# A change to a kernel

A Trainium2 kernel in raw Bass. Each change is traced through the code before it is run; then its result is given, and at the end why.

## The inputs

From the reference program:

~~~python
kernel_name = 'mk_xattn_ffn_d4_seqx_r8_3d7530'
~~~

The reference program's inputs, by name, type and shape:

~~~text
x: float32 [64, 64, 128]
ctx_1024: float32 [64, 64, 128]
L0_xattn_Wq: float32 [128, 128]
L0_xattn_bq: float32 [128]
L0_xattn_Wk: float32 [128, 128]
L0_xattn_bk: float32 [128]
L0_xattn_Wv: float32 [128, 128]
L0_xattn_bv: float32 [128]
L0_xattn_Wo: float32 [128, 128]
L0_xattn_bo: float32 [128]
L0_ffn_router_w: float32 [8, 128]
L0_ffn_expert_w1: float32 [8, 512, 128]
L0_ffn_expert_b1: float32 [8, 512]
L0_ffn_expert_w2: float32 [8, 128, 512]
L0_ffn_expert_b2: float32 [8, 128]
L1_xattn_Wq: float32 [128, 128]
L1_xattn_bq: float32 [128]
L1_xattn_Wk: float32 [128, 128]
L1_xattn_bk: float32 [128]
L1_xattn_Wv: float32 [128, 128]
L1_xattn_bv: float32 [128]
L1_xattn_Wo: float32 [128, 128]
L1_xattn_bo: float32 [128]
L1_ffn_router_w: float32 [16, 128]
L1_ffn_router_b: float32 [16]
L1_ffn_w1: float32 [16, 128, 512]
L1_ffn_b1: float32 [16, 512]
L1_ffn_w2: float32 [16, 512, 128]
L1_ffn_b2: float32 [16, 128]
L2_xattn_igate_w: float32 [8, 384]
L2_xattn_igate_b: float32 [8]
L2_xattn_fgate_w: float32 [8, 384]
L2_xattn_fgate_b: float32 [8]
L2_xattn_out_w: float32 [128]
L2_ffn_Wr: float32 [8, 128]
L2_ffn_W1: float32 [8, 128, 512]
L2_ffn_b1: float32 [8, 512]
L2_ffn_W2: float32 [8, 512, 128]
L2_ffn_b2: float32 [8, 128]
L2_ffn_fw1: float32 [128, 512]
L2_ffn_fb1: float32 [512]
L2_ffn_fw2: float32 [512, 128]
L2_ffn_fb2: float32 [128]
L3_xattn_Wq: float32 [128, 128]
L3_xattn_bq: float32 [128]
L3_xattn_Wk: float32 [128, 128]
L3_xattn_bk: float32 [128]
L3_xattn_Wv: float32 [128, 128]
L3_xattn_bv: float32 [128]
L3_xattn_Wo: float32 [128, 128]
L3_xattn_bo: float32 [128]
L3_ffn_w1: float32 [512, 128]
L3_ffn_conv_w: float32 [512, 1, 3]
L3_ffn_conv_b: float32 [512]
L3_ffn_w2: float32 [128, 512]
~~~

## The kernel

This version passes the check below. Parts that the changes do not touch are left out, as marked.

~~~python
import numpy as np
from contextlib import ExitStack
import concourse.bass as bass
from concourse import mybir
FP32 = mybir.dt.float32
BF16 = mybir.dt.bfloat16
F16 = mybir.dt.float16
I32 = mybir.dt.int32
U32 = mybir.dt.uint32
ALU = mybir.AluOpType
ACT = mybir.ActivationFunctionType
AX = mybir.AxisListType
B, S, C = 64, 64, 128
TOK = B * S
P = 128
TILES = TOK // P
GT = 4
GROUP = GT * P
NG = TILES // GT
# ... lines 20 to 22 left out
FK = FF // P
TOP_K = 2
class Chain:
    def __init__(self, engine, sem):
        self.engine, self.sem, self.n = engine, sem, 0
# ... lines 28 to 30 left out
    def sync(self):
        self.engine.wait_ge(self.sem, self.n)
    def step(self, instruction):
        self.done(instruction)
        self.sync()
class Kit:
    def __init__(self, nc, A, ctx):
        self.nc, self.A = nc, A
        sb = lambda name, shape, dt=FP32: ctx.enter_context(nc.sbuf_tensor(name, shape, dt))
        self.X = sb("residual", [P, TILES, C])
# ... lines 41 to 45 left out
        self.normed = nc.dram_tensor("normed_rows", (TOK, C), FP32, kind="Internal").ap()
        self.expert_out = nc.dram_tensor("expert_rows", (max(m.tiles for m in MOES.values()) * P, C), FP32, kind="Internal").ap()
        self.marks = ctx.enter_context(nc.semaphore("marks"))
        self.minus_half = sb("minus_half", [P, GT])
        self.ident = sb("identity", [P, P])
        self.ones = sb("ones", [P, P])
        self.not_earlier = sb("not_earlier", [P, P])
        self.iota = sb("iota", [P, P])
        self.ones16, self.not_earlier16 = sb("ones16", [P, P], F16), sb("not_earlier16", [P, P], F16)
        self.gate = sb("gate", [P, TOP_K, TILES])
        self.iota_by = sb("iota_by", [P, P, GT * TOP_K], F16)
        self.token_by = sb("token_by", [P, TILES, TOP_K], F16)
# ... lines 58 to 63 stand in the diff
    taken = []
    def clear():
        if taken:
            nc.clear_and_free_semaphores(taken)
            nc.all_engine_barrier()
    stack.callback(clear)
    def sem(name):
        taken.append(nc.alloc_semaphore(name=f"{tag}_{name}"))
        return taken[-1]
# ... lines 73 to 76 left out
def pipelined(engine, steps, count, step, loop_from, loop_to):
    assert (loop_to - loop_from) % 2 == 0
    def plain(a, b):
        for n in range(a, b):
            step(n, n % 2, lambda i: 0 <= i < count, lambda i, k: i >= k)
    plain(steps[0], loop_from)
    with engine.Fori(0, (loop_to - loop_from) // 2) as m:
        for u in range(2):
            step(m * 2 + (loop_from + u), (loop_from + u) % 2, lambda i: True, lambda i, k: True)
    plain(loop_to, steps[1])
class Inputs:
    def __init__(self, kit, sem):
        self.kit, self.ident_in, self.loaded = kit, sem("ident_in"), sem("loaded")
        self.x_in = [sem(f"x_in{g}") for g in range(NG)]
# ... lines 91 to 94 left out
    def load_constants(self, sp):
        kit, A = self.kit, self.kit.A
        sp.dma_start(kit.not_earlier[:, :], A["not_earlier"]).then_inc(self.loaded, 16)
        sp.dma_start(kit.ones[:, :], A["ones"]).then_inc(self.loaded, 16)
        sp.dma_start(kit.iota[:, :], A["iota"].to_broadcast([P, P])).then_inc(self.loaded, 16)
        sp.dma_start(kit.token[:, :], A["token"]).then_inc(self.loaded, 16)
    def lay_out(self, pool):
        kit, nc = self.kit, self.kit.nc
        pool.wait_ge(self.loaded, 64)
        nc.gpsimd.tensor_copy(kit.ones16[:, :], kit.ones[:, :])
        nc.gpsimd.tensor_copy(kit.not_earlier16[:, :], kit.not_earlier[:, :])
        nc.gpsimd.tensor_copy(kit.iota_by[:, :, :], kit.iota[:, :].unsqueeze(2).to_broadcast([P, P, GT * TOP_K]))
        nc.gpsimd.tensor_scalar(kit.token_by[:, :, :], kit.token[:, :].unsqueeze(2).to_broadcast([P, TILES, TOP_K]), float(-TOK // 2), None, ALU.add)
class Fetched:
    RING = 2 * GT
    def __init__(self, kit, tag, sb, sem):
        self.kit, self.nc, self.rows_there = kit, kit.nc, MOES[tag].tiles * P
# ... lines 112 to 123 left out
        X = self.kit.X
# ... lines 125 to 134 left out
def mha(kit, tag, experts=None, ahead=None, ternary=None):
    nc, A = kit.nc, kit.A
    H, DH = 16, C // 16
    HH, HP, VW = H // 2, H // 2, 2 * DH + 2
    NB, V_RING, PARTS = GROUP // S, 3, 4
# ... lines 140 to 142 left out
    with ExitStack() as st:
        sb, ps, sem = scoped(nc, st, tag)
        W = {n: sb(n, [C, C]) for n in ("Wq", "Wk", "Wv", "Wo")}
        bias = {n: sb(n, [C, 1]) for n in ("bq", "bk", "bv")}
        bo = sb("bo", [P, C])
        cT = [sb(f"cT{i}", [C, GROUP]) for i in range(2)]
        stats, mv, var, rstd, shift = sb("stats", [P, GT, 6]), sb("mv", [P, GT, 2]), sb("var", [P, GT]), sb("rstd", [P, GT]), sb("shift", [P, GT])
        xn, xnT = sb("xn", [P, GT, C]), sb("xnT", [C, GROUP])
        QT, KT = [sb(f"QT{i}", [C, GROUP]) for i in range(2)], [sb(f"KT{i}", [C, GROUP]) for i in range(2)]
        Km, V2 = [sb(f"Km{i}", [C, HH, GROUP]) for i in range(2)], sb("V2", [P, V_RING * NB, HP, VW])
        D, PT = [sb(f"D{i}", [P, H * S]) for i in range(2)], [sb(f"PT{i}", [P, H * S]) for i in range(2)]
# ... lines 154 to 157 left out
        p_j, p_t, p_o, p_y = (ps(n, [P, 512]) for n in ("p_j", "p_t", "p_o", "p_y"))
        k_in, rest_in, v_blank = sem("k_in"), sem("rest_in"), sem("v_blank")
        keys_blank, first_keys_in = [sem(f"keys_blank{i}") for i in range(2)], sem("first_keys_in")
        ctx_in, keys_in = [sem(f"ctx_in{i}") for i in range(2)], [sem(f"keys_in{i}") for i in range(2)]
        dve, var_ready, rstd_ready, shift_ready, xn_ready, xT_ps, xnT_ready, q_ps, qT_ready, k_ps, kT_ready, v_ps, v_ready, bo_added = (
            sem(n) for n in "dve var_ready rstd_ready shift_ready xn_ready xT_ps xnT_ready q_ps qT_ready k_ps kT_ready v_ps v_ready bo_added".split())
        s_ps, mx_ready, d_ready, t_ps, pT_ready, o_ps, rs_ready, o_ready, oT_ps, oT_ready, y_ps, y_out, y_added = (
            sem(n) for n in "s_ps mx_ready d_ready t_ps pT_ready o_ps rs_ready o_ready oT_ps oT_ready y_ps y_out y_added".split())
        X = kit.X
# ... lines 167 to 172 left out
        group_at = lambda n, lead: (n + lead) // GT if (n + lead) % GT == 0 and 0 <= (n + lead) // GT < NG else None
# ... lines 174 to 183 left out
        due_keys = lambda n: [g for g in range(NG) if keys_at(g) == n]
        due = lambda n, what: [g for g in range(NG) if rows_at(g)[what] == n]
        due_half = lambda n, what, i: [g for g in range(NG) if rows_at(g)[what][i] == n]
# ... lines 187 to 189 left out
        def _(sp):
# ... lines 191 to 193 left out
            def context(g):
                s = g % 2
                if g >= 2:
                    sp.wait_ge(v_ps, g - 1)
                sp.dma_start(cT[s][:, :], A["ctxT"][:, g * GROUP:(g + 1) * GROUP]).then_inc(ctx_in[s], 16)
            def keys(g):
                s = g % 2
                if g < 2:
                    sp.wait_ge(keys_blank[g], 1)
                sp.wait_ge(kT_ready, g + 1)
                if g >= 2:
                    sp.wait_ge(s_ps, GT * (g - 2) + GT)
                for h in range(BY_POOL if g == 0 else 0, H):
                    own = slice(h * DH, (h + 1) * DH)
                    sp.dma_start(Km[s][own, h % HH, :], KT[s][own, :]).then_inc(keys_in[s], 16)
            context(0)
            sp.dma_start(W["Wk"][:, :], A[f"{tag}_Wk"]).then_inc(k_in, 16)
            sp.dma_start(bias["bk"][:, :], column("bk")).then_inc(k_in, 16)
            if inputs:
                inputs.load_x(sp, range(1, 2))
            context(1)
            if inputs:
                inputs.load_x(sp, range(2, 3))
            for g in range(NG):
# ... lines 218 to 226 left out
            sp.wait_ge(rest_in, 16 * 6)
# ... lines 228 to 230 left out
        def _(pool):
            def roots(g):
                pool.wait_ge(var_ready, g + 1)
                if g >= 1:
                    pool.wait_ge(xn_ready, g)
                nc.gpsimd.tensor_tensor(rstd[:, :], var[:, :], kit.minus_half[:, :], ALU.pow).then_inc(rstd_ready, 1)
            def add_bias(g):
                pool.wait_ge(rest_in, 16 * 6)
                pool.wait_ge(xn_ready, g + 1)
                x = X[:, g * GT:(g + 1) * GT, :]
                nc.gpsimd.tensor_tensor(x, x, bo[:, :].unsqueeze(1).to_broadcast([P, GT, C]), ALU.add).then_inc(bo_added, 1)
            def add_y(j):
                pool.wait_ge(bo_added, j // GT + 1)
                pool.wait_ge(y_out, j + 1)
                nc.gpsimd.tensor_tensor(X[:, j, :], X[:, j, :], ysb[j % 2][:, :], ALU.add).then_inc(y_added, 1)
# ... lines 246 to 248 left out
            for n in range(FIRST, LAST):
# ... lines 250 to 255 left out
                if inputs and n == -GT:
                    pool.wait_ge(kT_ready, 1)
                    pool.wait_ge(keys_blank[0], 1)
                    for h in range(BY_POOL):
                        own = slice(h * DH, (h + 1) * DH)
                        pool.dma_start(Km[0][own, h % HH, :], KT[0][own, :]).then_inc(first_keys_in, 16)
# ... lines 262 to 270 left out
        def _(act):
# ... lines 272 to 286 left out
            def keys(g):
                act.wait_ge(k_ps, g + 1)
                if g >= 2:
                    act.wait_ge(keys_in[g % 2], keys_there(g - 2))
                nc.scalar.activation(KT[g % 2][:, :], p_j[:, :], ACT.Identity, bias=bias["bk"][:, :]).then_inc(kT_ready, 1)
            def values(g):
                if g == 0:
                    act.wait_ge(v_blank, 3)
                act.wait_ge(v_ps, g + 1)
                if g >= V_RING:
                    act.wait_ge(o_ps, GT * (g - V_RING) + GT)
                slots = V2[:, g % V_RING * NB:(g % V_RING + 1) * NB].rearrange("p (t e) i c -> p t e i c", e=2)
                for e in range(2):
                    for a in range(2):
                        ins = nc.scalar.activation(slots[a * S:(a + 1) * S, :, e, :, a * DH:(a + 1) * DH],
                                                   p_j[e * S:(e + 1) * S, :].rearrange("p (t i c) -> p t i c", t=GT, c=2 * DH)[:, :, :, a * DH:(a + 1) * DH], ACT.Copy)
                ins.then_inc(v_ready, 1)
# ... lines 304 to 440 left out
        def _(pe):
# ... lines 442 to 475 left out
                nc.tensor.matmul(p_y[:, P:P + C], OT[:, :], W["Wo"][:, :], start=True, stop=True).then_inc(y_ps, 1)
# ... lines 477 to 490 left out
            def keys(g):
                pe.wait_ge(ctx_in[g % 2], 16 * (g // 2 + 1))
                if g == 1:
                    pe.wait_ge(v_ready, 1)
                if g >= 2:
                    pe.wait_ge(qT_ready, g)
                nc.tensor.matmul(p_j[:, :], W["Wk"][:, :], cT[g % 2][:, :], start=True, stop=True).then_inc(k_ps, 1)
            def values(g):
                if g == 0:
                    pe.wait_ge(rest_in, 16 * 6)
                pe.wait_ge(kT_ready, g + 1)
                for t in range(GT):
                    ins = nc.tensor.matmul(p_j[:, t * C:(t + 1) * C], cT[g % 2][:, t * P:(t + 1) * P], W["Wv"][:, :], start=True, stop=True)
                ins.then_inc(v_ps, 1)
# ... lines 505 to 543 left out
        self.tiles = most + most % 2
# ... lines 545 to 549 left out
def layer(kit, mix, tag):
    with ExitStack() as st:
        sb, _, _ = scoped(kit.nc, st, tag + "_w")
        E = MOES[tag].experts
        kit.W1, kit.W2 = sb("w1", [C, E, FF]), sb("w2", [P, E, FK, C])
        kit.B1, kit.B2 = sb("b1", [P, E, FK]), sb("b2", [P, E, C])
        mix()
        moe(kit, tag)
def load_experts(kit, engine, tag, part=0, parts=1):
    A, E = kit.A, MOES[tag].experts
    some = slice(part * E // parts, (part + 1) * E // parts)
# ... lines 561 to 563 left out
    if part == parts - 1:
# ... lines 565 to 567 left out
        R = MOES[tag].routed
# ... lines 569 to 574 left out
        sb, _, _ = scoped(nc, st, tag)
        r = Route()
        r.top = sb("top", [P, TILES, 8])
        r.values = r.top[:, :, 0:TOP_K]
# ... lines 579 to 591 left out
def route(kit, tag, r):
    nc, A, m = kit.nc, kit.A, MOES[tag]
    E, R, T, Q = m.experts, m.routed, TILES, GT * TOP_K
    with ExitStack() as st:
        sb, ps, sem = scoped(nc, st, tag + "_r")
        iota, ident = kit.iota, kit.ident
# ... lines 598 to 607 left out
        both = sb("both", [P, E, T], F16)
# ... lines 609 to 615 left out
        p_x = [ps(f"p_x{i}", [P, GROUP]) for i in range(2)]
# ... lines 617 to 620 left out
        xn_ready, xT_ps, xT_ready, logits_ps, lg_read, lg_ready, topped, kept, blank = (
# ... lines 622 to 624 left out
        X = kit.X
        block = st.enter_context(nc.Block())
        PART = 2 * GT
        PARTS = T // PART
# ... lines 629 to 632 left out
        group = lambda t, n: t[:, n * GT:(n + 1) * GT, :].rearrange("p t k -> p (t k)")
# ... lines 634 to 640 left out
        def _(pool):
# ... lines 642 to 644 left out
            for q in range(PARTS):
                some = [P, PART, R]
# ... lines 647 to 725 left out
        def _(v):
            c = Chain(v, dve)
            tt, ts = nc.vector.tensor_tensor, nc.vector.tensor_scalar
# ... lines 729 to 742 left out
            for g in range(NG):
                tiles = slice(g * GT, (g + 1) * GT)
# ... lines 745 to 832 left out
            for n in range(NG):
                s = n % 2
                tt(at_tile[s][:, :, :], group(r.slot_tile, n).unsqueeze(1).to_broadcast([P, m.tiles, Q]),
                   kit.iota_by[:, 0:m.tiles, :], ALU.is_equal).then_inc(matched, 1)
                if n >= 2:
                    v.wait_ge(summed, n - 1)
                tt(at_row[s][:, :, :], group(r.slot_row, n).unsqueeze(1).to_broadcast([P, P, Q]), kit.iota_by[:, :, :], ALU.is_equal).then_inc(rows_ready, 1)
                v.wait_ge(matched, n + 1)
                tt(token_at[s][:, :, :], at_tile[s][:, :, :], group(kit.token_by, n).unsqueeze(1).to_broadcast([P, m.tiles, Q]), ALU.mult).then_inc(tokens_ready, 1)
# ... lines 842 to 846 left out
            v.wait_ge(summed, NG)
            nc.vector.tensor_scalar(r.row_token[:, :], p_rows[:, 0:m.tiles], float(TOK // 2), None, ALU.add).then_inc(listed, 1)
            v.wait_ge(te_ps, 1)
            nc.vector.tensor_scalar(r.tile_expert[:, :], p_w[0:1, P:P + m.tiles], float(E - 1), None, ALU.min).then_inc(listed, 1)
            v.wait_ge(listed, 2)
            c.sync()
def gates(kit, tag, r, v, done):
    nc, m = kit.nc, MOES[tag]
    c = Chain(v, done)
    tt, ts = nc.vector.tensor_tensor, nc.vector.tensor_scalar
# ... lines 857 to 881 left out
def run_experts(kit, tag, r):
    nc, m = kit.nc, MOES[tag]
    T, D = m.tiles, 4
    with ExitStack() as st:
        sb, ps, sem = scoped(nc, st, tag + "_e")
# ... lines 887 to 889 left out
        p_x, p_h, p_y = ([ps(f"{n}{i}", [P, 512]) for i in range(2)] for n in ("p_x", "p_h", "p_y"))
        in_done, out_done = [sem(f"in_done{i}") for i in range(D)], [sem(f"out_done{i}") for i in range(D)]
        x_ps, xT_ready, w1_ready, h_ps, hb_ready, g_ready, y_ps, y_ready = (
            sem(n) for n in "x_ps xT_ready w1_ready h_ps hb_ready g_ready y_ps y_ready".split())
# ... lines 894 to 896 left out
        def experts_of(engine, first, n):
            inside = [i for i in range(first, first + n) if 0 <= i < T] if isinstance(first, int) else None
            tiles = r.tile_expert[0:1, bass.ds(first, n)] if inside is None else r.tile_expert[0:1, inside[0]:inside[-1] + 1]
            _, found = nc.values_load_multi_w_load_instructions(
                tiles, engines=[engine.engine], min_val=0, max_val=m.experts - 1,
                skip_runtime_bounds_check_because="a count of experts held to at most the last one when it is made")
            return dict(zip(range(n) if inside is None else [i - first for i in inside], found))
        def run(engine, begin, ahead, n, step):
            starts = range(begin, T + 2, D)
            whole = [b for b in starts if b >= 2 * D and b + D + 2 < T]
            def plain(b):
                expert = experts_of(engine, b + ahead, n) if b + ahead < T and b + ahead + n > 0 else {}
                for u in range(D):
                    step(b + u, (begin + u) % D, expert, u, lambda i: 0 <= i < T, lambda i, k: i >= k)
            for b in starts:
                if b < whole[0]:
                    plain(b)
            with engine.Fori(0, len(whole)) as turn:
                b = turn * D + whole[0]
                expert = experts_of(engine, b + ahead, n)
                for u in range(D):
                    step(b + u, (begin + u) % D, expert, u, lambda i: True, lambda i, k: True)
            for b in starts:
                if b > whole[-1]:
                    plain(b)
# ... lines 922 to 937 left out
        def _(act):
            act.wait_ge(*experts)
            def step(n, s, expert, u, live, after):
                if live(n + 3):
                    if after(n + 3, D):
                        act.wait_ge(h_ps, n)
                    nc.scalar.activation(w1[(s + 3) % D][:, :], kit.W1[:, bass.ds(expert[u], 1), :].squeeze(1), ACT.Copy).then_inc(w1_ready, 1)
                if live(n):
                    act.wait_ge(hb_ready, n + 1)
                    hidden = hT[s][:, :, :].rearrange("p k t -> p (k t)")
                    nc.scalar.activation(hidden, hidden, ACT.Gelu).then_inc(g_ready, 1)
            run(act, -3, 3, D, step)
        @block.vector
        def _(v):
            gates(kit, tag, r, v, gated)
            v.wait_ge(*experts)
            def step(n, s, expert, u, live, after):
                if live(n):
                    v.wait_ge(h_ps, n + 1)
                    if after(n, D):
                        v.wait_ge(y_ps, n - D + 1)
                    nc.vector.tensor_tensor(hT[s][:, :, :], p_h[s % 2][:, :].rearrange("p (k t) -> p k t", t=P),
                                            kit.B1[:, bass.ds(expert[u + 2], 1), :].squeeze(1).unsqueeze(2).to_broadcast([P, FK, P]), ALU.add).then_inc(hb_ready, 1)
                if live(n + 2):
                    v.wait_ge(x_ps, n + 3)
                    if after(n + 2, D):
                        v.wait_ge(h_ps, n - 1)
                    nc.vector.tensor_copy(xT[:, (s + 2) % D, :], p_x[s % 2][:, 0:P]).then_inc(xT_ready, 1)
                if live(n - 2):
                    v.wait_ge(y_ps, n - 1)
                    if after(n - 2, D):
                        v.wait_ge(out_done[(s + 2) % D], (n - s) * 4 + (s // 2) * 16 - 16)
                    nc.vector.tensor_tensor(y[:, (s + 2) % D, :], p_y[s % 2][:, 0:C], kit.B2[:, bass.ds(expert[u], 1), :].squeeze(1), ALU.add).then_inc(y_ready, 1)
            run(v, -2, -2, D + 2, step)
        @block.tensor
        def _(pe):
            pe.wait_ge(*experts)
            def step(n, s, expert, u, live, after):
                if live(n):
                    pe.wait_ge(xT_ready, n + 1)
                    pe.wait_ge(w1_ready, n + 1)
                    if after(n, 2):
                        pe.wait_ge(hb_ready, n - 1)
                    for k in range(FK):
                        ins = nc.tensor.matmul(p_h[s % 2][:, k * P:(k + 1) * P], w1[s][:, k * P:(k + 1) * P], xT[:, s, :], start=True, stop=True)
                    ins.then_inc(h_ps, 1)
                if live(n + 2):
                    pe.wait_ge(in_done[(s + 2) % D], (n - s) * 4 + (s // 2) * 16 + 16)
                    if after(n + 2, 2):
                        pe.wait_ge(xT_ready, n + 1)
                    nc.tensor.transpose(p_x[s % 2][:, 0:P], xin[:, (s + 2) % D, :], kit.ident[:, :]).then_inc(x_ps, 1)
                if live(n - 2):
                    pe.wait_ge(g_ready, n - 1)
                    if after(n - 2, 2):
                        pe.wait_ge(y_ready, n - 3)
                    for k in range(FK):
                        ins = nc.tensor.matmul(p_y[s % 2][:, 0:C], hT[(s + 2) % D][:, k, :], kit.W2[:, bass.ds(expert[u], 1), k, :].squeeze(1),
                                               start=(k == 0), stop=(k == FK - 1))
                    ins.then_inc(y_ps, 1)
            run(pe, -2, -2, D, step)
class Results:
    def __init__(self, kit, tag, sb, sem):
        self.kit, self.nc, self.rows_there = kit, kit.nc, MOES[tag].tiles * P
        self.rows, self.where = ([sb(f"{n}{i}", shape, dt) for i in range(2)] for n, shape, dt in (
# ... lines 1002 to 1006 left out
    def add(self, v, g, s, live):
        nc, X = self.nc, self.kit.X
# ... lines 1009 to 1022 left out
        self.kit.passed(v)
    def fetch(self, pool, g, s, after):
        pool.wait_ge(self.staged, g + 1)
        if after(g, 2):
            pool.wait_ge(self.added, g - 1)
        self.kit.passed(pool)
        for j in range(GT):
            for k in range(TOP_K):
                self.nc.gpsimd.indirect_dma_start(
                    out=self.rows[s][:, j, k, :], out_offset=None, in_=self.kit.expert_out[0:self.rows_there, :],
                    in_offset=bass.IndirectOffsetOnAxis(ap=self.where[s][:, j, k:k + 1], axis=0)).then_inc(self.here[s][j], 16)
# ... lines 1034 to 1040 stand in the diff
        bias = {n: sb(n, [C, 1]) for n in ("bq", "bk", "bv")}
        bo = sb("bo", [P, C])
        cT = [sb(f"cT{i}", [C, GROUP]) for i in range(2)]
# ... lines 1044 to 1050 stand in the diff
        p_v = ps("p_v", [P, 1024])
# ... lines 1052 to 1082 stand in the diff
                results.fetch(pool, g, g, lambda i, k: i >= k)
            def step(n, s, live, after):
                if live(n + 4):
                    results.fetch(pool, n + 4, s, after)
# ... lines 1087 to 1093 stand in the diff
                if isinstance(n, int) and n in LOADS:
                    load_experts(kit, act, ahead, LOADS.index(n), len(LOADS))
                if live(n - 1):
                    act.wait_ge(d_ready, n)
                    nc.scalar.activation(Pm[:, :, :], Pm[:, :, :], ACT.Exp, scale=SCALE).then_inc(e_ready, 1)
                if live(n + 2):
                    act.wait_ge(var_ready, n + 3)
# ... lines 1101 to 1111 stand in the diff
                if live(n - 1):
                    act.wait_ge(t_ps, n)
                    nc.scalar.activation(PT[:, :], p_st[0:S, :], ACT.Copy).then_inc(pT_ready, 1)
                if live(n + 1):
                    act.wait_ge(q_ps, n + 2)
                    if after(n + 1, 2):
                        act.wait_ge(s_ps, n)
                    nc.scalar.activation(QT[t][:, :], p_q[:, :], ACT.Identity, bias=bias["bq"][:, :]).then_inc(qT_ready, 1)
# ... lines 1120 to 1132 stand in the diff
                if live(n - 1):
                    v.wait_ge(s_ps, n)
                    s3 = p_st[:, 0:PAIRS * S].rearrange("p (j k) -> p j k", k=S)
                    nc.vector.tensor_reduce(mx[:, :], s3, AX.X, ALU.max).then_inc(mx_ready, 1)
                    v.wait_ge(mx_ready, n)
                    if after(n - 1, 1):
                        v.wait_ge(t_ps, n - 1)
                    tt(Pm[:, :, :], s3, wide(mx), ALU.subtract).then_inc(d_ready, 1)
                if live(n + 2):
                    results.add(v, n + 2, s, lambda i: live(i))
                    for j in range(GT):
# ... lines 1144 to 1160 stand in the diff
                    v.wait_ge(sums, 2 * n - 1)
                    nc.vector.reciprocal(rs[:, :], su[:, :]).then_inc(sums, 1)
                    v.wait_ge(sums, 2 * n)
                    tt(Pm[:, :, :], Pm[:, :, :], wide(rs), ALU.mult).then_inc(p_ready, 1)
                if live(n - 2):
                    m = n - 2
                    v.wait_ge(a_ps, m + 1)
                    v.wait_ge(y_ps, m + 1)
                    nc.vector.scalar_tensor_tensor(aT[:, :], p_a[:, :], bias["bv"][:, :], xnT[:, group(m)], ALU.add, ALU.add).then_inc(a_ready, 1)
                if live(n + 2):
                    v.wait_ge(std_ready, n + 3)
                    nc.vector.reciprocal(rstd[:, :], std[:, :]).then_inc(rstd_ready, 1)
                    v.wait_ge(rstd_ready, n + 3)
                    if after(n + 2, 2):
                        v.wait_ge(xT_ps, n + 1)
# ... lines 1176 to 1188 stand in the diff
            run(v, step)
        @block.tensor
        def _(pe):
# ... lines 1192 to 1197 stand in the diff
                    pe.wait_ge(qT_ready, n)
# ... lines 1199 to 1250 stand in the diff
                if live(n + 1):
                    pe.wait_ge(xnT_ready, n + 2)
                    if after(n + 1, 1):
                        pe.wait_ge(qT_ready, n + 1)
                    nc.tensor.matmul(p_q[:, :], w["Wq"][:, :], xnT[:, group(n + 1)], start=True, stop=True).then_inc(q_ps, 1)
            run(pe, step)
def mlstm(kit, tag, experts, ahead):
    nc, A = kit.nc, kit.A
    H, DH = 8, 16
    HH, HP = H // 2, H // 2
    VW = 2 * DH + 2
    NB = GROUP // S
# ... lines 1263 to 1269 left out
    RING, PARTS = 8, NG - 2
    with ExitStack() as st:
        sb, ps, sem = scoped(nc, st, tag)
# ... lines 1273 to 1278 left out
        QT, V2 = sb("QT", [C, TOK]), sb("V2", [P, B, HP, VW])
        left, en = [sb(f"left{i}", [P, GROUP]) for i in range(2)], sb("en", [P, HALVES, 2, H, CHUNKS])
        cT, c2 = [sb(f"cT{i}", [C, GROUP]) for i in range(2)], [sb(f"c2_{i}", [P, NB, C]) for i in range(2)]
# ... lines 1282 to 1284 left out
        fg, ig, soft, cs, minus_g, minus_m = (sb(n, [P, CHUNK]) for n in "fg ig soft cs minus_g minus_m".split())
        low = soft
        Km, right = [sb(f"Km{i}", [C, NB, HH, S]) for i in range(2)], [sb(f"right{i}", [P, NB, HH, S]) for i in range(2)]
        D = sb("D", [P, H * S])
# ... lines 1289 to 1292 left out
        p_x, p_g, p_t, p_o = (ps(n, [P, 512]) for n in ("p_x", "p_g", "p_t", "p_o"))
        p_d, p_q = ps("p_d", [P, 1024]), ps("p_q", [P, 1024])
# ... lines 1295 to 1297 left out
        ctxT_in, ctx_in = [sem(f"ctxT_in{i}") for i in range(2)], [sem(f"ctx_in{i}") for i in range(2)]
        keys_in, right_in = [sem(f"keys_in{i}") for i in range(2)], [sem(f"right_in{i}") for i in range(2)]
        stored = sem("stored")
        dve, var_ready, std_ready, shift_ready, xn_ready, xT_ps, qT_ready, v_made, g_ps, kv_done = (
            sem(n) for n in "dve var_ready std_ready shift_ready xn_ready xT_ps qT_ready v_made g_ps kv_done".split())
        fi_ready, abs_ready, exp_ready, log_ready, chained, low_ready, low_ps, en_exp, en_ready = (
            sem(n) for n in "fi_ready abs_ready exp_ready log_ready chained low_ready low_ps en_exp en_ready".split())
        d_ps, s_ps, e_ready, c_ready, t_ps, cT_ready, o_ps, sums_ready, normed, cen_ready, sq_ready, hv_ready, root_ready, hr_ready, scaled, halves_set, last_scaled, y_added = (
            sem(n) for n in "d_ps s_ps e_ready c_ready t_ps cT_ready o_ps sums_ready normed cen_ready sq_ready hv_ready root_ready hr_ready scaled halves_set last_scaled y_added".split())
        X = kit.X
# ... lines 1308 to 1314 left out
        def _(sp):
            col = lambda name: A[name].rearrange("(c a) -> c a", a=1)
            for dst, src in ((gate_w[:, :, :, :], A[f"{tag}_gate_w"]), (ib[:, :], col(f"{tag}_igate_b")), (fb[:, :], col(f"{tag}_fgate_b")),
                             (out_w[:, :], A[f"{tag}_out_w"].rearrange("(a c) -> a c", a=1).to_broadcast([P, C])),
                             (later32[0:S, :], A["later"]), (later32[S:P, :], A["later"])):
                sp.dma_start(dst, src).then_inc(consts_in, 16)
            def context(g):
                s = g % 2
                if g >= 2:
                    sp.wait_ge(kv_done, g - 1)
                sp.dma_start(cT[s][:, :], A["ctxT"][:, g * GROUP:(g + 1) * GROUP]).then_inc(ctxT_in[s], 16)
                if g >= 2:
                    sp.wait_ge(v_made, g - 1)
                for twice in range(2):
                    sp.dma_start(c2[s][twice * S:(twice + 1) * S, :, :],
                                 A["ctx"][g * GROUP:(g + 1) * GROUP, :].rearrange("(b s) c -> s b c", s=S)).then_inc(ctx_in[s], 16)
            def keys(g):
                s = g % 2
                if g >= 2:
                    sp.wait_ge(s_ps, GT * (g - 1))
                for i in range(H):
                    q = slice(i * DH, (i + 1) * DH)
                    sp.dma_start(Km[s][q, :, i % HH, :], A["ctxT"][q, g * GROUP:(g + 1) * GROUP].rearrange("c (b t) -> c b t", t=S)).then_inc(keys_in[s], 16)
# ... lines 1338 to 1357 left out
            for g in range(2):
                context(g)
            for f in range(HALVES):
                sp.dma_start(spread_g[f].rearrange("h j b i t -> (h j b) (i t)"), A["zeros"].to_broadcast([H * CHUNKS * 4, HH * S])).then_inc(blank, 16)
            for g in range(2, NG):
                context(g)
                if 3 <= g <= 4:
                    s = g - 3
                    sp.wait_ge(zeroed, 4 * s + 4)
                    for r in range(2):
                        sp.dma_start(right[s][r * S + HH:r * S + H, :, :, :].rearrange("p b h t -> p b (h t)"),
                                     A["own_head"].unsqueeze(1).to_broadcast([HH, NB, HH * S])).then_inc(right_in[s], 16)
                    keys(s)
# ... lines 1371 to 1374 left out
            for g in range(2, NG):
                keys(g)
# ... lines 1377 to 1381 left out
        def _(pool):
# ... lines 1383 to 1386 left out
            for k in range(NP - 1):
# ... lines 1388 to 1391 left out
                nc.gpsimd.tensor_tensor(h, h, hr[:, k % RING].unsqueeze(2).to_broadcast([P, 2 * H, DH]), ALU.mult).then_inc(scaled, 1)
                pool.wait_ge(scaled, SCALE * k + 2)
                wide = h.rearrange("p (u h) c -> p u (h c)", u=2)
                nc.gpsimd.tensor_tensor(wide, wide, out_w[:, :].unsqueeze(1).to_broadcast([P, 2, C]), ALU.mult).then_inc(scaled, 1)
        @block.scalar
        def _(act):
            act.wait_ge(consts_in, 16 * 6)
            act.wait_ge(set_up, SET_UP)
            def gates(g):
                s = g % 2
                act.wait_ge(ctx_in[s], 32 * (g // 2 + 1))
                for a in range(2):
                    ins = nc.scalar.activation(V2[a * S:(a + 1) * S, g * NB:(g + 1) * NB, :, a * DH:(a + 1) * DH],
# ... lines 1405 to 1413 left out
                ins.then_inc(xn_ready, 1)
                act.wait_ge(xT_ps, g + 1)
                nc.scalar.activation(QT[:, g * GROUP:(g + 1) * GROUP], p_x[:, :], ACT.Copy).then_inc(qT_ready, 1)
            def forget_gates(f):
                q = rows(f)
                act.wait_ge(g_ps, f + 1)
                nc.scalar.activation(fg[q, :], p_g[q, 0:CHUNK], ACT.Identity, bias=fb[q, :]).then_inc(fi_ready, 1)
                nc.scalar.activation(ig[q, :], p_g[q, CHUNK:2 * CHUNK], ACT.Identity, bias=ib[q, :]).then_inc(fi_ready, 1)
# ... lines 1422 to 1424 left out
            def soft_logarithm(f):
                act.wait_ge(exp_ready, f + 1)
                nc.scalar.activation(soft[rows(f), :], soft[rows(f), :], ACT.Ln, bias=1.0).then_inc(log_ready, 1)
            def least(f):
                act.wait_ge(low_ps, f + 1)
                nc.scalar.activation(en[:, f].rearrange("p u h c -> p (u h c)"), p_x[:, 0:2 * ROWS], ACT.Exp).then_inc(en_exp, 1)
# ... lines 1431 to 1446 left out
            def variances(k):
                act.wait_ge(hv_ready, k + 1)
                if k < NP - 1:
                    nc.scalar.activation(hv[:, k % RING], hv[:, k % RING], ACT.Identity, bias=ln_eps[:, :]).then_inc(root_ready, 1)
                else:
                    nc.scalar.activation(hv[:, k % RING], hv[:, k % RING], ACT.Sqrt, bias=ln_eps[:, :]).then_inc(root_ready, 1)
# ... lines 1453 to 1483 left out
        def _(v):
            tt, ts, stt = nc.vector.tensor_tensor, nc.vector.tensor_scalar, nc.vector.scalar_tensor_tensor
# ... lines 1486 to 1635 left out
        def _(pe):
# ... lines 1637 to 1671 left out
            def scores(j):
# ... lines 1673 to 1684 left out
                for b in range(2):
                    for r in range(2):
                        ins = nc.tensor.matmul(at(p_d, b, r), left[g % 2][half(r), (t * 2 + b) * S:(t * 2 + b + 1) * S], right[g % 2][half(r), t * 2 + b], start=False, stop=True,
                                               skip_group_check=True)
# ... lines 1689 to 1695 left out
            def values(j):
                u = j % 2
                pe.wait_ge(cT_ready, j + 1)
                if u == 0 and j >= 2:
                    if j == 2:
                        pe.wait_ge(fi_ready, 2 * HALVES)
                    if j >= 4:
                        pe.wait_ge(normed, NORM * (j // 2 - 2) + 3)
                for i in range(HP):
                    for b in range(2):
                        ins = nc.tensor.matmul(outs(j // 2)[b * S:(b + 1) * S, (u * HP + i) * VW:(u * HP + i + 1) * VW],
                                               CT[u][:, i * P + b * S:i * P + (b + 1) * S], V2[:, 2 * j + b, i, :], start=True, stop=True)
                ins.then_inc(o_ps, 1)
# ... lines 1709 to 1728 left out
class TernaryWeights:
    STEPS, SUMMED, SPLIT = 15, 3, 7
    def __init__(self, kit, tag, q, sb, sem):
        self.kit, self.tag, self.q = kit, tag, q
# ... lines 1733 to 1737 left out
        self.loaded, self.set_up, self.w_ps, self.mean_ready, self.split, self.placed = (sem(f"t_{n}") for n in "loaded set_up w_ps mean_ready split placed".split())
    def load(self, engine):
        A, tag = self.kit.A, self.tag
# ... lines 1741 to 1746 left out
    def ternarise(self, v, n):
        nc, q, wq = self.kit.nc, self.q, self.wq
        tt, ts = nc.vector.tensor_tensor, nc.vector.tensor_scalar
        both = (self.w1[:, :], self.w2[:, :, :].rearrange("p k c -> p (k c)"))
# ... lines 1751 to 1811 left out
        sb, _, _ = scoped(kit.nc, st, ffn)
        q = Quantised(sb)
        mha(kit, attn, experts, ternary=(ffn, q))
        quantised_ffn(kit, ffn, q, out)
def quantised_ffn(kit, tag, q, out):
    nc, A = kit.nc, kit.A
    TAPS, ROUND = q.TAPS, q.ROUND
    with ExitStack() as st:
        sb, ps, sem = scoped(nc, st, tag + "_m")
# ... lines 1821 to 1830 left out
        p_x = [ps(f"p_x{i}", [P, 512]) for i in range(2)]
        p_h = [ps(f"p_h{i}", [P, FF]) for i in range(2)]
        p_t = [ps(f"p_t{i}", [P, 2 * FF], BF16) for i in range(2)]
        p_y = [ps(f"p_y{i}", [P, 512]) for i in range(2)]
        set_up, dve, max_ready, stored = (sem(n) for n in "set_up dve max_ready stored".split())
        sums, var_ready, rstd_ready, shift_ready, xn_ready, scale_ready, rounded, xq_ready, xT_ps, xT_ready = (
            sem(n) for n in "sums var_ready rstd_ready shift_ready xn_ready scale_ready rounded xq_ready xT_ps xT_ready".split())
        h_ps, s_ready, scaled, hq_ready, hT_ps, hT_ready, y_ps, y_added = (
            sem(n) for n in "h_ps s_ready scaled hq_ready hT_ps hT_ready y_ps y_added".split())
        X = kit.X
# ... lines 1841 to 1863 left out
        def _(v):
            tt, ts, stt = nc.vector.tensor_tensor, nc.vector.tensor_scalar, nc.vector.scalar_tensor_tensor
# ... lines 1866 to 1974 left out
        def _(pe):
            def hidden(j):
# ... lines 1977 to 1982 left out
                for k in range(TAPS):
                    for i in range(2):
                        ins = nc.tensor.matmul(p_h[s][i * S:(i + 1) * S, :], xT[j // GT % 2][:, b + i, k:k + S], q.w1t[:, k, :], start=False, stop=(k == TAPS - 1),
                                               skip_group_check=True)
# ... lines 1987 to 2020 left out
def build(nc, A, out, phases=range(4)):
    with ExitStack() as ctx:
        kit = Kit(nc, A, ctx)
# ... lines 2024 to 2029 left out
def arrays_for(inputs):
# ... lines 2031 to 2048 left out
    bias = lambda b: np.ascontiguousarray(b.reshape(-1, FK, P).transpose(2, 0, 1))
# ... lines 2050 to 2085 left out
    arrays, A = {}, {}
    for name, a in arrays_for(inputs).items():
        arrays[f"in_{name}_dram"] = a
        A[name] = nc.dram_tensor(f"in_{name}_dram", a.shape, mybir.dt.from_np(a.dtype), kind="ExternalInput").ap()
# ... lines 2090 to 2093 left out
~~~

## The check

Each version is built for the chip and then run in the instruction-level simulator with its race detector on. The run must end, and the outputs must be finite and agree with the reference within bounds. A version can fail by a data race, a semaphore race, a deadlock, NaN or inf, wrong values, a read of memory that it has not written, or a refusal by the build. The simulator fills memory that was never written with NaN and refuses most reads of bytes that still belong to an earlier tile.

## Change 1, to the kernel above

~~~diff
--- before.py
+++ after.py
@@ -58,6 +58,9 @@
         self.slot_back = sb("slot_back", [P, TILES, TOP_K], I32)
     def passed(self, engine):
         engine.sem_inc(self.marks, 1)
+def keep_busy(kit, bank, products):
+    for _ in range(products):
+        kit.nc.tensor.matmul(bank[:, 0:P], kit.ident[:, :], kit.ident[:, :], start=True, stop=True)
 def scoped(nc, stack, tag):
     sb = lambda name, shape, dt=FP32: stack.enter_context(nc.sbuf_tensor(f"{tag}_{name}", shape, dt))
     ps = lambda name, shape, dt=FP32: stack.enter_context(nc.psum_tensor(f"{tag}_{name}", shape, dt))
@@ -1034,7 +1037,7 @@
 def attention(kit, tag, experts, ahead):
     nc, A = kit.nc, kit.A
     SCALE = C ** -0.5
-    NB = GROUP // S
+    NB, EARLY = GROUP // S, 3
     with ExitStack() as st:
         sb, ps, sem = scoped(nc, st, tag)
         w = {n: sb(n, [C, C]) for n in ("Wq", "Wk", "Wv", "Wo")}
@@ -1044,7 +1047,7 @@
         stats, mv, var, std, rstd = sb("stats", [P, GT, 6]), sb("mv", [P, GT, 2]), sb("var", [P, GT]), sb("std", [P, GT]), sb("rstd", [P, GT])
         xn = [sb(f"xn{i}", [P, GT, C]) for i in range(2)]
         xnT = sb("xnT", [C, TOK])
-        QT, KT, V = ([sb(f"{n}{i}", shape) for i in range(2)] for n, shape in (("QT", [C, GROUP]), ("KT", [C, GROUP]), ("V", [S, NB * C])))
+        QT, KT, V = [sb(f"QT{i}", [C, GROUP]) for i in range(2)], sb("KT", [C, TOK]), sb("V", [S, NG, NB * C])
         Pm, mx, su, rs = sb("Pm", [P, PAIRS, S]), sb("mx", [P, PAIRS]), sb("su", [P, PAIRS]), sb("rs", [P, PAIRS])
         PT, aT = sb("PT", [S, GROUP]), sb("aT", [C, GROUP])
         p_x, p_q, p_k, p_st, p_a, p_y = (ps(n, [P, 512]) for n in ("p_x", "p_q", "p_k", "p_st", "p_a", "p_y"))
@@ -1052,31 +1055,33 @@
         kv_in, rest_in, dve, var_ready, std_ready, rstd_ready = (sem(n) for n in ("kv_in", "rest_in", "dve", "var_ready", "std_ready", "rstd_ready"))
         ctx_in = [sem(f"ctx_in{i}") for i in range(2)]
         (xn_ready, xT_ps, xnT_ready, q_ps, k_ps, v_ps, qT_ready, kT_ready, v_ready, s_ps, mx_ready, d_ready, e_ready, sums, p_ready, t_ps,
-         pT_ready, a_ps, a_ready, y_ps, y_added, bo_cleared) = (sem(n) for n in (
+         pT_ready, a_ps, a_ready, y_ps, y_added, bo_added) = (sem(n) for n in (
              "xn_ready xT_ps xnT_ready q_ps k_ps v_ps qT_ready kT_ready v_ready s_ps mx_ready d_ready e_ready sums p_ready t_ps "
-             "pT_ready a_ps a_ready y_ps y_added bo_cleared").split())
+             "pT_ready a_ps a_ready y_ps y_added bo_added").split())
         X = kit.X
         results = Results(kit, experts, sb, sem)
         block = st.enter_context(nc.Block())
         group, tiles = lambda n: bass.ds(n * GROUP, GROUP), lambda n: bass.ds(n * GT, GT)
         def run(engine, step):
-            pipelined(engine, (-2, NG + 2), NG, step, 2, NG - 4)
+            for n in range(-2, NG + 2):
+                step(n, n % 2, lambda i: 0 <= i < NG, lambda i, k: i >= k)
         @block.sync
         def _(sp):
+            def context(g):
+                if g >= 2:
+                    sp.wait_ge(v_ps, g - 1)
+                sp.dma_start(cT[g % 2][:, :], A["ctxT"][:, group(g)]).then_inc(ctx_in[g % 2], 16)
+            context(0)
             for n in ("Wk", "Wv"):
                 sp.dma_start(w[n][:, :], A[f"{tag}_{n}"]).then_inc(kv_in, 16)
+            context(1)
             for n in ("Wq", "Wo"):
                 sp.dma_start(w[n][:, :], A[f"{tag}_{n}"]).then_inc(rest_in, 16)
             for n in bias:
                 sp.dma_start(bias[n][:, :], A[f"{tag}_{n}"].rearrange("(c a) -> c a", a=1)).then_inc(rest_in, 16)
-            sp.wait_ge(bo_cleared, 1)
-            sp.dma_start(bo[0:1, :], A[f"{tag}_bo"].rearrange("(a c) -> a c", a=1)).then_inc(rest_in, 16)
-            def step(n, s, live, after):
-                if live(n + 1):
-                    if after(n + 1, 2):
-                        sp.wait_ge(v_ps, n)
-                    sp.dma_start(cT[1 - s][:, :], A["ctxT"][:, group(n + 1)]).then_inc(ctx_in[1 - s], 16)
-            run(sp, step)
+            sp.dma_start(bo[:, :], A[f"{tag}_bo"].rearrange("(a c) -> a c", a=1).to_broadcast([P, C])).then_inc(rest_in, 16)
+            for g in range(2, NG):
+                context(g)
         @block.gpsimd
         def _(pool):
             for g in range(2):
@@ -1087,7 +1092,12 @@
             run(pool, step)
         @block.scalar
         def _(act):
+            def values(g):
+                act.wait_ge(v_ps, g + 1)
+                nc.scalar.activation(V[:, g, :], p_v[0:S, :], ACT.Copy).then_inc(v_ready, 1)
             act.wait_ge(rest_in, 96)
+            for g in range(EARLY - 2):
+                values(g)
             LOADS = (0, 1, 4, 5, 6, 7)
             def step(n, s, live, after):
                 t = 1 - s
@@ -1101,11 +1111,8 @@
                     if after(n + 2, 1):
                         act.wait_ge(rstd_ready, n + 2)
                     nc.scalar.activation(std[:, :], var[:, :], ACT.Sqrt).then_inc(std_ready, 1)
-                if live(n):
-                    act.wait_ge(v_ps, n + 1)
-                    if after(n, 2):
-                        act.wait_ge(a_ps, n - 1)
-                    nc.scalar.activation(V[s][:, :], p_v[0:S, :], ACT.Copy).then_inc(v_ready, 1)
+                if live(n + EARLY):
+                    values(n + EARLY)
                 if live(n + 1):
                     act.wait_ge(xT_ps, n + 2)
                     nc.scalar.activation(xnT[:, group(n + 1)], p_x[:, :], ACT.Copy).then_inc(xnT_ready, 1)
@@ -1120,13 +1127,17 @@
             run(act, step)
         @block.vector
         def _(v):
-            nc.vector.memset(bo[:, :], 0.0).then_inc(bo_cleared, 1)
+            def keys(g):
+                v.wait_ge(k_ps, g + 1)
+                nc.vector.tensor_scalar(KT[:, group(g)], p_k[:, :], bias["bk"][:, :], None, ALU.add).then_inc(kT_ready, 1)
             results.stage(0, 0)
             results.stage(1, 1)
             v.sem_inc(a_ready, 1)
             v.sem_inc(y_added, 1)
             v.wait_ge(rest_in, 96)
             tt, ts = nc.vector.tensor_tensor, nc.vector.tensor_scalar
+            for g in range(EARLY - 2):
+                keys(g)
             def step(n, s, live, after):
                 x = lambda j: X[:, bass.ds((n + 2) * GT + j, 1), :].squeeze(1)
                 wide = lambda t: t[:, :].unsqueeze(2).to_broadcast([P, PAIRS, S])
@@ -1144,17 +1155,13 @@
                         ins = nc.vector.bn_stats(stats[:, j, :], x(j))
                     ins.then_inc(dve, 1)
                     v.wait_ge(dve, 2 * n + 5)
-                    kit.passed(v)
                     for j in range(GT):
                         ins = nc.vector.bn_aggr(mv[:, j, :], stats[:, j, :])
                     ins.then_inc(dve, 1)
                     v.wait_ge(dve, 2 * n + 6)
                     ts(var[:, :], mv[:, :, 1], LN_EPS, None, ALU.add).then_inc(var_ready, 1)
-                if live(n):
-                    v.wait_ge(k_ps, n + 1)
-                    if after(n, 2):
-                        v.wait_ge(s_ps, n - 1)
-                    ts(KT[s][:, :], p_k[:, :], bias["bk"][:, :], None, ALU.add).then_inc(kT_ready, 1)
+                if live(n + EARLY):
+                    keys(n + EARLY)
                 if live(n - 1):
                     v.wait_ge(e_ready, n)
                     nc.vector.tensor_reduce(su[:, :], Pm[:, :, :], AX.X, ALU.add).then_inc(sums, 1)
@@ -1176,13 +1183,16 @@
                     for j in range(GT):
                         ins = ts(xn[s][:, j, :], x(j), mv[:, j, 0:1], rstd[:, j:j + 1], ALU.subtract, ALU.mult)
                     ins.then_inc(xn_ready, 1)
+                    v.wait_ge(xn_ready, n + 3)
+                    some = X[:, tiles(n + 2), :]
+                    tt(some, some, bo[:, :].unsqueeze(1).to_broadcast([P, GT, C]), ALU.add).then_inc(bo_added, 1)
                 if live(n - 2):
                     m = n - 2
                     v.wait_ge(y_ps, m + 2)
+                    v.wait_ge(bo_added, m + 1)
                     xg = X[:, tiles(m), :]
                     tt(xg, xg, p_y[:, :].rearrange("p (t c) -> p t c", c=C), ALU.add).then_inc(y_added, 1)
                     v.wait_ge(y_added, m + 2)
-                    kit.passed(v)
                     for j in range(GT):
                         t = bass.ds(m * GT + j, 1)
                         nc.vector.bn_stats(kit.row_stats[:, t, :].squeeze(1), X[:, t, :].squeeze(1))
@@ -1192,6 +1202,18 @@
             pe.sem_inc(y_ps, 1)
             pe.wait_ge(rest_in, 96)
             pe.wait_ge(kv_in, 32)
+            def keys_values(g):
+                pe.wait_ge(ctx_in[g % 2], 16 * (g // 2 + 1))
+                if g >= 1:
+                    pe.wait_ge(kT_ready, g)
+                nc.tensor.matmul(p_k[:, :], w["Wk"][:, :], cT[g % 2][:, :], start=True, stop=True).then_inc(k_ps, 1)
+                if g >= 1:
+                    pe.wait_ge(v_ready, g)
+                for b in range(NB):
+                    ins = nc.tensor.matmul(p_v[0:S, b * C:(b + 1) * C], cT[g % 2][:, b * S:(b + 1) * S], w["Wv"][:, :], start=True, stop=True)
+                ins.then_inc(v_ps, 1)
+            for g in range(EARLY - 2):
+                keys_values(g)
             def step(n, s, live, after):
                 t = 1 - s
                 if live(n - 1):
@@ -1199,52 +1221,40 @@
                     pe.wait_ge(kT_ready, n)
                     if after(n - 1, 1):
                         pe.wait_ge(pT_ready, n - 1)
-                    kit.passed(pe)
                     for b in range(NB):
                         c = slice(b * S, (b + 1) * S)
-                        ins = nc.tensor.matmul(p_st[b % 2 * S:(b % 2 + 1) * S, b // 2 * S:(b // 2 + 1) * S], QT[t][:, c], KT[t][:, c],
+                        ins = nc.tensor.matmul(p_st[b % 2 * S:(b % 2 + 1) * S, b // 2 * S:(b // 2 + 1) * S], QT[t][:, c], KT[:, (n - 1) * GROUP + b * S:(n - 1) * GROUP + (b + 1) * S],
                                                start=True, stop=True)
                     ins.then_inc(s_ps, 1)
-                if live(n):
-                    pe.wait_ge(ctx_in[s], 8 * (n - s) + 16)
-                    if after(n, 1):
-                        pe.wait_ge(kT_ready, n)
-                    nc.tensor.matmul(p_k[:, :], w["Wk"][:, :], cT[s][:, :], start=True, stop=True).then_inc(k_ps, 1)
-                    if after(n, 1):
-                        pe.wait_ge(v_ready, n)
-                    kit.passed(pe)
-                    for b in range(NB):
-                        ins = nc.tensor.matmul(p_v[0:S, b * C:(b + 1) * C], cT[s][:, b * S:(b + 1) * S], w["Wv"][:, :], start=True, stop=True)
-                    ins.then_inc(v_ps, 1)
+                if live(n + EARLY):
+                    keys_values(n + EARLY)
                 if live(n - 2):
                     m = n - 2
                     pe.wait_ge(v_ready, m + 1)
                     pe.wait_ge(pT_ready, m + 1)
                     pe.wait_ge(a_ready, m + 1)
-                    kit.passed(pe)
                     for b in range(NB):
-                        ins = nc.tensor.matmul(p_a[:, b * S:(b + 1) * S], V[s][:, b * C:(b + 1) * C], PT[:, b * S:(b + 1) * S], start=True, stop=True)
+                        ins = nc.tensor.matmul(p_a[:, b * S:(b + 1) * S], V[:, m, b * C:(b + 1) * C], PT[:, b * S:(b + 1) * S], start=True, stop=True)
                     ins.then_inc(a_ps, 1)
                 if live(n + 1):
-                    pe.wait_ge(xn_ready, n + 2)
                     if after(n + 1, 1):
                         pe.wait_ge(xnT_ready, n + 1)
+                    keep_busy(kit, p_x, 4)
+                    pe.wait_ge(xn_ready, n + 2)
                     for j in range(GT):
                         ins = nc.tensor.transpose(p_x[:, j * P:(j + 1) * P], xn[t][:, j, :], kit.ident[:, :])
                     ins.then_inc(xT_ps, 1)
                 if live(n - 2):
                     m = n - 2
                     pe.wait_ge(y_added, m + 1)
-                    nc.tensor.matmul(p_y[:, :].rearrange("p (t c) -> p t c", c=C), kit.ones[:, :], bo[:, :].unsqueeze(1).to_broadcast([P, GT, C]), start=True, stop=False,
-                                     skip_group_check=True)
                     pe.wait_ge(a_ready, m + 2)
                     for j in range(GT):
-                        ins = nc.tensor.matmul(p_y[:, j * C:(j + 1) * C], aT[:, j * P:(j + 1) * P], w["Wo"][:, :], start=False, stop=(j == GT - 1),
-                                               skip_group_check=True)
+                        ins = nc.tensor.matmul(p_y[:, j * C:(j + 1) * C], aT[:, j * P:(j + 1) * P], w["Wo"][:, :], start=True, stop=True)
                     ins.then_inc(y_ps, 1)
                 if live(n - 1):
+                    pe.wait_ge(qT_ready, min(n + 1, NG))
+                    keep_busy(kit, p_q, 3)
                     pe.wait_ge(p_ready, n)
-                    kit.passed(pe)
                     for j in range(PAIRS):
                         ins = nc.tensor.transpose(p_st[0:S, j * P:(j + 1) * P], Pm[:, j, :], kit.ident[:, :])
                     ins.then_inc(t_ps, 1)
~~~

### Trace

1. The diff in order.
 - `keep_busy`: fp32 matmuls of `ident` by `ident` into 128 columns of a given bank.
 - `attention`: `EARLY = 3`. `KT` becomes `[C, TOK]` and `V` becomes `[S, NG, NB*C]`, single whole-length buffers. `bo_cleared` becomes `bo_added`.
 - `run`: a plain Python loop, n = -2..9, instead of `pipelined`.
 - sync: `context(g)` fills `cT[g % 2]`; `bo` is loaded broadcast to all partitions.
 - ACT: `values(g)` for 0, then for n+3. DVE: `keys(g)` likewise; memset of `bo` removed; new add of `bo` into `X`; new wait on `bo_added`.
 - PE: `keys_values(g)`; fillers into `p_x` and `p_q`; no bias matmul; y products with `start=True, stop=True`. The `kit.passed` calls on DVE and PE in this diff are removed.

2. Coverage. TILES = 32, NG = 8, GROUP = 512, NB = 8. The prologue does g = 0 on all three engines. Steps n = -2..4 do g = 1..7; n = 5 gives 8, not live. Each group is made once. `LOADS` omits 2 and 3, but its test on n is unchanged, and the other ints each call it as before. `pool` fetches 0 and 1, then n+4 = 2..7 for n = -2..3, with slot parity n % 2 equal to (n+4) % 2.

3. Context slots. `rest_in` gets Wq, Wo, three biases and bo: 6 × 16 = 96, matching each wait. `kv_in` gets 32. `context(2)` waits `v_ps >= 1`; PE finishes K(0) and V(0) in order, as the Trainium skill's TensorE page says for MATMULs, so both readers of `cT[0]` are done. PE then waits `ctx_in[0] >= 16*(2//2+1) = 32`. For g = 7, `v_ps >= 6` covers g = 5, and the value waited is 16*4 = 64: four loads of slot 1 (1, 3, 5, 7). The next load on a semaphore is issued only after its earlier wait passed, so increments do not mix.

4. Does a K or V product overwrite PSUM still being read? K(g) into `p_k` waits `kT_ready >= g`, so DVE has read g-1. V(g) into `p_v` waits `v_ready >= g`. DVE and ACT wait `k_ps >= g+1` and `v_ps >= g+1`. No two engines hold one bank together.

5. The removed waits `s_ps >= n-1` and `a_ps >= n-1` guarded the two-slot KT and V. Now `KT[:, group(g)]` and `V[:, g, :]` are written once in the block. Scores of n-1 read columns (n-1)*512 + b*64 after `kT_ready >= n`; the a-products read `V[:, m]` after `v_ready >= m+1`. At n = 1 that is columns 0..511 with count 1; at n = 9, m = 7, count 8. No reuse remains.

6. `keep_busy(kit, p_x, 4)` in step n. The last reader of `p_x` is the ACT copy of group n, counted by `xnT_ready = n+1`. PE waits for that when n+1 >= 1. At n = -1 nothing in this block has used `p_x`. The real transposes follow on PE, and ACT reads only at `xT_ps >= n+2`. The fillers carry no increment and precede the transposes in PE order. `ident` is the same operand as the transposes use.

7. `keep_busy(kit, p_q, 3)` sits ahead of q(n+1) in step n. Products issued so far are groups 0..n, so freedom of the bank needs `qT_ready >= n+1`. The code waits `min(n+1, NG)`: n = 1 gives 2, n = 4 gives 5, n = 8 gives min(9, 8) = 8. ACT writes QT(n) in its step n-1, waiting `q_ps >= n+1` from PE's step n-1 and `s_ps >= n-1` from the start of that same PE step. Both precede. The q(n+1) product overwrites the filler with `start=True`. Correct and no cycle.

8. Could the longer lead of K and V deadlock? PE step n, K/V(n+3), needs `kT_ready >= n+3` and `v_ready >= n+3`, made in step n-1 by DVE and ACT, plus a context released by `v_ps >= n+2`, which counts V(n+1). First trip: PE makes 0; DVE and ACT take 0; at n = -2 PE makes 1; ACT does Sqrt(0), then values(1); DVE makes var(0), then keys(1), then waits `std_ready >= 1`. Sqrt(0) is ahead of values(1) on ACT, so this clears. Middle, n = 3: PE scores(2), K/V(6), a(1) needing `a_ready >= 2` and `pT_ready >= 2` from step 2; transposes(4) need `xn_ready >= 5` from DVE step 2; y(1) needs `a_ready >= 3`, which DVE reaches after Exp(2), scores and K(6), all ahead of y. Then p_ready 3. Last, n = 9: only a(7), its aT, y(7), the add and the `row_stats` after it. All proceed.

9. The bias. Earlier, ones times row 0 of `bo` put it into `p_y`; now every partition of `bo` holds it and DVE adds it to `X[group n+2]`. xn must see X before the bias: `v.wait_ge(xn_ready, n+3)` closes the read by the normalisation, and the statistics were waited through `dve`. The later y add waits `bo_added >= m+1`, at m = 0 value 1 and at m = 7 value 8, equal to one increment per group. `row_stats` are taken after `y_added >= m+2`. The sum X + bo + aT·Wo is the same as before.

10. y products. Four separate 128-column slices each with `start=True, stop=True`. A later start clears bits over the bank but not data, as the skill's PSUM page states, and no slice accumulates again. `y_added >= m+1` counts the initial 1, so DVE has read m-1.

11. Removed `kit.passed`: `marks` is incremented and no printed line waits on it. The adjacent `dve`, `y_added`, `p_ready` and similar waits remain.

12. Space. KT grows 4 to 16 KiB, V 8 to 32 KiB: 36 KiB more per partition. The attention block's large tensors come to roughly 92 KiB with the result rows, while `mlstm`, also beside an expert set, holds QT 16, V2 34, Km 16, right 16, c2 8, cT 4, left 4, D 4 and more. The expert counts are left out, so no exact total; the comparison gives no sign of overflow. PSUM stays at six single banks plus `p_v` of two: eight.

13. Operands: `V[:, m, b*C:(b+1)*C]` is `[64,128]` against `PT` `[64,64]`, giving `[128,64]` in `p_a`. `KT` slices are `[128,64]`. The DVE bias add has all inputs in SBUF from partition 0.

14. Weighing: no fault found. The riskiest new access is the filler into `p_q`, closed by `pe.wait_ge(qT_ready, min(n + 1, NG))`. The residual doubt is the SBUF total with left-out sizes. The forecast is a pass.

Verdict before the run: it passes the check (chance of passing: 88 in 100).

### Result

The version passed the check. It also gave the right result on a Trainium2 chip.

## Why change 1 passed

A near version failed with a data race:

~~~text
PsumBankConflict: PSUM bank conflict (core 0): DVE READ(L1_xattn_p_k) and the earlier PE WRITE(L1_xattn_p_k) both use PSUM bank 2, partitions 0-31, and nothing orders them: the earlier instruction is PE instruction #1894 and engine DVE is only synchronized with PE instructions through #1875.
Prior Instruction I-6651 :  PE Matmult out=[dt.float32@L1_xattn_p_k_set:[[512, 128], [1, 128]]] in=[dt.float32@identity_set:[[128, 128], [1, 128]], dt.float32@identity_set:[[128, 128], [1, 128]]] start_tensor_calc=True stop_tensor_calc=True tile_size=(128, 128) tile_position=(0, 0) 
[cut]
~~~

From that version to this one:

~~~diff
--- before.py
+++ after.py
@@ -1237,10 +1237,9 @@
                         ins = nc.tensor.matmul(p_a[:, b * S:(b + 1) * S], V[:, m, b * C:(b + 1) * C], PT[:, b * S:(b + 1) * S], start=True, stop=True)
                     ins.then_inc(a_ps, 1)
-                if live(n - 1):
-                    keep_busy(kit, p_k, 4)
                 if live(n + 1):
-                    pe.wait_ge(xn_ready, n + 2)
                     if after(n + 1, 1):
                         pe.wait_ge(xnT_ready, n + 1)
+                    keep_busy(kit, p_x, 4)
+                    pe.wait_ge(xn_ready, n + 2)
                     for j in range(GT):
                         ins = nc.tensor.transpose(p_x[:, j * P:(j + 1) * P], xn[t][:, j, :], kit.ident[:, :])
@@ -1254,5 +1253,6 @@
                     ins.then_inc(y_ps, 1)
                 if live(n - 1):
-                    keep_busy(kit, p_k, 3)
+                    pe.wait_ge(qT_ready, min(n + 1, NG))
+                    keep_busy(kit, p_q, 3)
                     pe.wait_ge(p_ready, n)
                     for j in range(PAIRS):
~~~

The place most easily broken is a filler that writes a bank whose last result another engine is still reading. `keep_busy` itself holds no wait, so it takes a wait placed before it to show that the bank was read.

In the near version `keep_busy(kit, p_k, 4)` and `keep_busy(kit, p_k, 3)` follow `keys_values(n + EARLY)` with no wait on the `kT_ready` count of that new product. DVE's `keys` waits `k_ps`, which the K product raises, and then reads `p_k`. PE may already be writing fillers there. The message says so: DVE reads `L1_xattn_p_k`, synchronised with PE only through #1875, while #1894, a matmul of `identity` by `identity`, writes the same bank. #1875 is likely the K product. Which of the two calls issued #1894 is not named. From n = 2 on, the second call is ordered indirectly: PE has waited `a_ready >= m + 2`, which DVE raises after `keys(n + EARLY)`. The first call has no such cover up to n = 4, nor has the second at n = 1.

Here neither filler writes `p_k`: they move to `p_x` and `p_q`, behind waits that count the ACT read of those banks. The first comes after `pe.wait_ge(xnT_ready, n + 1)`, which shows that `p_x` of group n was copied. The second comes after `pe.wait_ge(qT_ready, min(n + 1, NG))`, which covers all products of groups 0 to n (at n = 8, count 8). The next transposes or q product follow on PE.

The rule, two engines never on one PSUM bank and quadrant unordered, is in the message and in the Trainium skill's PSUM page.

The trace in hindsight. The forecast was right. Steps 6 and 7 decided it: they name the reader of each filler's bank and the wait that counts that read. Step 12 has one false figure, "D 4": `D` in `mlstm` is one `[P, H * S]` fp32 tensor with H = 8, so 512 × 4 bytes, 2 KiB. Its growth of 36 KiB recounts correctly (12 for `KT`, 24 for `V`). Step 12 also rested on a rough sum, "roughly 92 KiB", with `PAIRS` and the expert counts left out; the build's acceptance settles that doubt. Step 11 rested on printed lines only for waits on `marks`; the pass shows that the removed `kit.passed` calls were not needed in the simulator, and the chip result was right as well.

To carry over. When dummy matmuls are added to keep PE busy, find the last engine that reads the chosen PSUM bank and check that PE waits, before the dummy, for the count of that read including the newest product.
